# A change to a kernel

A Trainium2 kernel in raw Bass for eight cores. Each change is traced through the code before it is run; then its result is given, and at the end why.

## The inputs

From the reference program:

~~~python
kernel_name = 'mk_decoder_postln_d1_seqx_r8_95b9ea'
~~~

The reference program's inputs, by name, type and shape, before any split over the cores:

~~~text
x: float32 [16, 56, 256]
ctx_2048: float32 [16, 1500, 256]
mask_BxS2_ik0: int32 [16, 1500]
L0_attn_Wq: float32 [256, 256]
L0_attn_bq: float32 [256]
L0_attn_Wk: float32 [256, 128]
L0_attn_bk: float32 [128]
L0_attn_Wv: float32 [256, 128]
L0_attn_bv: float32 [128]
L0_attn_Wo: float32 [256, 256]
L0_attn_bo: float32 [256]
L0_attn_Wr: float32 [256, 16]
L0_attn_br: float32 [16]
L0_xattn_Wq: float32 [256, 256]
L0_xattn_bq: float32 [256]
L0_xattn_Wk: float32 [256, 256]
L0_xattn_bk: float32 [256]
L0_xattn_Wv: float32 [256, 256]
L0_xattn_bv: float32 [256]
L0_xattn_Wo: float32 [256, 256]
L0_xattn_bo: float32 [256]
L0_xattn_ln_gamma: float32 [256]
L0_xattn_ln_beta: float32 [256]
L0_xattn_residual_scale: float32 []
L0_ffn_weight_up: float32 [1024, 256]
L0_ffn_weight_down: float32 [256, 1024]
L0_ffn_norm_weight: float32 [256]
L0_ffn_gamma: float32 [256]
~~~

## The kernel

This version passes the check below. Parts that the changes do not touch are left out, as marked.

~~~python
from contextlib import ExitStack
import numpy as np
import concourse.bass as bass
from concourse import mybir
F32 = mybir.dt.float32
F32R = mybir.dt.float32r
BF16 = mybir.dt.bfloat16
I32 = mybir.dt.int32
ALU = mybir.AluOpType
ACT = mybir.ActivationFunctionType
AX = mybir.AxisListType
CORES = 8
BATCH, SEQ, D = 16, 56, 256
B = BATCH // CORES
CTX = 1500
NH, HD = 16, 16
NKV = 8
HID = 1024
SLOT = 64
KD = D // 128
HB = HID // 128
HG = 4
HN = HID // HG
CT = 125
NT = CTX // CT
NCH = 3
CH = CTX // NCH
TPC = NT // NCH
CHUNKS = B * NCH
PIECES = 2 + TPC
PAIR = 2 * SEQ
HQ = 4 * SEQ
CYCLES = B * NT // 2
RING = 4
PR = 4
CR = 3
# ... lines 37 to 53 stand in the diff
EXP_MIN = float(np.exp(np.float64(-CLIP)))
NEG = -1e30
MAGIC = 1.5 * 2.0 ** 23
QB = 127.0
R_BV1, R_BO1 = 384, 512
R_BO2, R_LNG, R_LNB, R_NW, R_FG, R_LATE = 0, 256, 512, 768, 1024, 1280
K_ID, K_DH, K_COS, K_SIN = 0, 128, 144, 160
C_BQ2, C_BK2, C_BV2, C_BR, C_RS = 176, 178, 180, 182, 183
# ... lines 62 to 74 stand in the diff
            return ctx.enter_context(nc.sbuf_tensor(name, shape, dt))
        def sem(name):
            return ctx.enter_context(nc.semaphore(name))
        SC = ctx.enter_context(nc.psum_tensor("SC", [128, 3, 2, 512], F32))
        A = [ctx.enter_context(nc.psum_tensor(f"A{i}", [128, 512], F32)) for i in range(2)]
        W = [SC[:, 2, i, :] for i in range(2)]
# ... lines 81 to 89 stand in the diff
        rl = sb("rl", [128, R_LATE])
        sgam, lng_rs = (rl[:, r:r + D] for r in (R_FG, R_LNG))
        ones = sb("ones", [128, 128])
        warm_w = sb("warm_w", [128, 128], BF16)
# ... lines 94 to 107 left out
        nbr = sb("nbr", [128, 1])
        rs = sb("rs", [128, 1])
        rs2 = sb("rs2", [128, 1])
        mski = sb("mski", [CT, B * NT], I32)
        mscale = sb("mscale", [CT, B * NT])
        mbias = sb("mbias", [CT, B * NT])
# ... lines 114 to 117 left out
        chi = sb("chi", [128, CS, 2, KD, HC], F32R)
        clo = sb("clo", [128, CS, 2, KD, HC], F32R)
        kst = [sb(f"kst{b}", [128, KD, CTX]) for b in range(B)]
        v2 = [sb(f"v2_{b}", [128, NT, NH // 2, 4, HD]) for b in range(B)]
        with ExitStack() as lent:
            def early(name, shape, dt=F32):
                return lent.enter_context(nc.sbuf_tensor(name, shape, dt))
            first_sb = early("first_sb", [128, F_ALL])
# ... lines 126 to 132 stand in the diff
            re = early("re", [128, D])
            xt = early("xt", [128, D])
            xb = early("xb", [128, D])
            y1 = early("y1", [128, D])[:, :]
            rcos = early("rcos", [128, 384])
            qkr = early("qkr", [128, 384])
            qT = early("qT", [128, 2, 128])
            pe = early("pe", [128, 2 * NKV * SLOT])
            kbd = early("kbd", [128, B, 2, SEQ])
            vbd = early("vbd", [128, 2, NKV, 32])
            pT = early("pT", [128, NKV, 128])
            oT = rcos[:, 0:D].rearrange("p (k n) -> p k n", k=KD)
            x1T = qkr[:, 0:D].rearrange("p (k n) -> p k n", k=KD)
            er = early("er", [SLOT, SLOT])
            sg = [early(f"sg{i}", [SLOT, SEQ + 4]) for i in range(3)]
            m8 = early("m8", [SLOT, 8])
# ... lines 149 to 160 left out
        xTt = first_sb[:, 0:F_QK].rearrange("p (k n) -> p k n", k=KD)
        w1 = first_sb[:, F_QK:F_ALL].rearrange("p (k n) -> p k n", k=KD)
        wv_raw = half0[:, 0:KD * D]
        c0_raw = [half0[:, KD * D:H_ALL].rearrange("p (k n) -> p k n", k=KD), half1[:, :, :]]
# ... lines 165 to 167 left out
        P = [sb(f"P{i}", [CT, NH * SEQ]) for i in range(PR)]
        swapped = sb("swapped", [128, KD, SEQ])
        rec = sb("rec", [128, KD, SEQ])
        num = sb("num", [128, KD, SEQ])
        num_high = sb("num_high", [128, KD, SEQ])
# ... lines 173 to 183 left out
        hT = [c[:, 0:2, :, :, :].rearrange("p c h k n -> p (c h k n)")[:, 0:HID].rearrange("p (k n) -> p k n", k=HB)
              for c in (chi, clo)]
        turned = [A[0], A[1], W[0], S[0]]
# ... lines 187 to 193 stand in the diff
        half_in = [sem(f"half_in{i}") for i in range(2)]
        c_in = [sem(f"c_in{i}") for i in range(CR)]
        wo_in = sem("wo_in")
# ... lines 197 to 203 left out
        set_ones = sem("set_ones")
# ... lines 205 to 220 left out
        qk_ready = sem("qk_ready")
        route_ready = sem("route_ready")
        v1_ready = sem("v1_ready")
        rope_cos = sem("rope_cos")
        rope_sin = sem("rope_sin")
        roped = sem("roped")
        er_ready = sem("er_ready")
# ... lines 228 to 234 stand in the diff
        kbd_ready = sem("kbd_ready")
        s1_dots = sem("s1_dots")
        s1_ready = sem("s1_ready")
        s1_max = sem("s1_max")
        s1_sub = sem("s1_sub")
# ... lines 240 to 256 left out
        y1_rstd = sem("y1_rstd")
        y1_normed = sem("y1_normed")
        x1T_ready = sem("x1T_ready")
# ... lines 260 to 266 stand in the diff
        k_ready = sem("k_ready")
        v_ready = sem("v_ready")
        qbd_ready = [sem(f"qbd_ready{k}") for k in range(KD)]
# ... lines 270 to 289 left out
        hT_ready = sem("hT_ready")
        hThi_ready = sem("hThi_ready")
        hTlo_ready = sem("hTlo_ready")
# ... lines 293 to 300 stand in the diff
        def chunk_in(n):
            return c_in[(n - 1) % CR], 16 * ((n - 1) // CR) + 16
        def raw(n):
            return craw[:, (n - 1) % CR, :, :, :]
# ... lines 305 to 308 left out
        def k_count(i):
            return sum(r < 2 for _, r in ORDER[:i + 1])
        def v_count(i):
            return sum(r >= 2 for _, r in ORDER[:i + 1])
        def hT_group(part, g):
            n = HB // HG
            return hT[part][:, n * g:n * g + n, :].rearrange("p k n -> p (k n)")
        def steps_at(c, cycles):
            return [step for step, cycle in enumerate(cycles) if cycle == c]
        def ternary_part(i, part):
            n = KD * HID // WP
            return (up_raw, down_raw)[i], slice(n * part, n * part + n)
        def at(n, r):
            return ORDER.index((n, r))
        def chunk_end(n):
            return max(at(n, r) for r in range(PIECES)) + 1
        block = ctx.enter_context(nc.Block())
        @block.sync
        def _(sp):
            def chunk(n):
                if n > CR:
                    sp.wait_ge(clo_ready, n - CR)
                sp.dma_start(raw(n), ctx_in[n - 1, :, :, :, :]).then_inc(c_in[(n - 1) % CR], 16)
            sp.dma_start(first_sb[:, :], first).then_inc(first_in, 16)
            sp.dma_start(consts_sb[:, :], consts).then_inc(consts_in, 16)
            sp.dma_start(half0[:, :], values_0).then_inc(half_in[0], 16)
# ... lines 335 to 341 stand in the diff
            sp.dma_start(re[:, :], rows_early[R_BO1:R_BO1 + D].partition_broadcast(128)).then_inc(re_in, 16)
            chunk(3)
            sp.dma_start(wq2[:, :, :], w_q2).then_inc(wq2_in, 16)
            sp.dma_start(mski[:, :], mask).then_inc(mask_in, 16)
            sp.dma_start(up_raw[:, :], w_up).then_inc(up_in, 16)
            sp.dma_start(down_raw[:, :], w_down).then_inc(down_in, 16)
            chunk(4)
            sp.dma_start(rl[:, :], rows_late.partition_broadcast(128)).then_inc(rl_in, 16)
            sp.dma_start(wo2[:, :, :], w_o2).then_inc(wo2_in, 16)
            chunk(5)
            sp.wait_ge(y3_ready, 1)
            sp.dma_start(out[0, :, :], y3[0:SEQ, :]).then_inc(y_out, 16)
            sp.wait_ge(y_out, 16 * B)
# ... lines 355 to 383 stand in the diff
                            rows_g = slice(32 * rg, 32 * rg + 32)
                            mm = te.matmul(S[rg][SLOT * b:SLOT * b + SLOT, PAIR * j:PAIR * j + PAIR],
                                           qT[rows_g, j, SLOT * b:SLOT * b + SLOT], kbd[rows_g, b, :, :],
                                           start=j == 0, stop=False)
                mm.then_inc(s1_dots, 1)
            def masks():
                te.wait_ge(s1_dots, 1)
                te.wait_ge(sel_ready, 1)
                te.wait_ge(negm_ready, 1)
                for j in range(2):
                    for rg in range(4):
                        for e in range(2):
                            for b in range(B):
                                rows_b = slice(32 * b, 32 * b + 32)
                                c = PAIR * j + SEQ * e
                                mm = te.matmul(S[rg][SLOT * b:SLOT * b + SLOT, c:c + SEQ],
                                               sel[rows_b, 4 * rg + 2 * j + e, :], negm[rows_b, :],
# ... lines 401 to 412 stand in the diff
                                mm = te.matmul(o, ones[0:1, 0:SLOT], brow[0:1, R_BV1:R_BO1], start=False, stop=True)
# ... lines 414 to 427 stand in the diff
                    for b in range(B):
                        c = 128 * (g // 4) + SLOT * b
                        mm = te.matmul(S[0][32 * (g % 4):32 * (g % 4) + 32, c:c + SLOT], vbd[:, b, g, :],
                                       pT[:, g, SLOT * b:SLOT * b + SLOT], start=True, stop=True)
                mm.then_inc(oT_ready, 1)
            def turn_reciprocals():
                te.wait_ge(p1_wide, 1)
                for h in range(2):
                    mm = te.matmul(S[2][:, 128 * h:128 * h + 128], st_wide[:, 128 * h:128 * h + 128], ident, start=True, stop=True)
                mm.then_inc(recT_ready, 1)
            def self_project():
                te.wait_ge(wo_in, 16)
                te.wait_ge(oT_copied, 1)
                for k in range(KD):
                    mm = te.matmul(S[1][:, 0:D], oT[:, k, :], wo[:, k, :], start=k == 0, stop=k == KD - 1)
                mm.then_inc(o1_ready, 1)
            def turn_rows():
                te.wait_ge(y1_normed, 1)
                for j in range(KD):
                    mm = te.transpose(S[2][:, 128 * j:128 * j + 128], x1[:, 128 * j:128 * j + 128], ident)
                mm.then_inc(x1T_ready, 1)
            def cross_queries():
                te.wait_ge(wq2_in, 16)
                te.wait_ge(x1T_copied, 1)
                for j in range(KD):
                    for k in range(KD):
                        mm = te.matmul(S[3 - 3 * j][:, 0:128], wq2[:, k, 128 * j:128 * j + 128],
                                       x1T[:, k, :], start=k == 0, stop=k == KD - 1)
                    mm.then_inc(q2_ready, 1)
            products = ((0, 0), (1, 0), (0, 1))
            def bank_free(ring_bank, end=len(ORDER)):
                before = last_piece(ring_bank, end)
                if before is not None:
                    if ORDER[before][1] < 2:
# ... lines 462 to 464 left out
            def product(i, s):
                n, r = ORDER[i]
# ... lines 467 to 469 left out
                if s == 0:
                    bank_free(RINGS[i], i)
                    if n == 0:
                        te.wait_ge(chi0_ready[0], 1)
# ... lines 474 to 480 stand in the diff
                    te.wait_ge(clo0_ready[0], 1)
                    if half == 1:
                        te.wait_ge(clo0_ready[1], 1)
                elif ci == 1:
                    te.wait_ge(clo_ready, n)
                c = (chi, clo)[ci]
                for k in range(KD):
                    first, last = s == 0 and k == 0, s == 2 and k == KD - 1
                    if r < 2:
                        mm = te.matmul(bank[:, 0:CH].rearrange("p (h n) -> p h n", h=2),
                                       wk[wi][:, k, 128 * r:128 * r + 128],
                                       c[:, n % CS, :, k, :], start=first, stop=last)
                    else:
                        at_half = CT * (r % 2)
                        mm = te.matmul(bank[0:CT, 0:D], c[:, n % CS, half, k, at_half:at_half + CT],
                                       wv[wi][:, k, :], start=first, stop=last)
                if s == 2:
                    mm.then_inc(piece_ready, 1)
            def parts(first, last, steps):
                for s in steps:
                    for i in range(first, last):
                        product(i, s)
            def pieces(first, last):
                for i in range(first, last):
                    parts(i, i + 1, range(3))
            def scores(c):
# ... lines 507 to 514 left out
                for h in range(2):
                    for r in range(KD):
                        for rg in range(4):
                            rows_g = slice(32 * rg, 32 * rg + 32)
                            n = HQ * h + PAIR * r
                            mm = te.matmul(S[rg][0:CT, n:n + PAIR], kst[b][rows_g, r, CT * (i + h):CT * (i + h) + CT],
                                           qbd[rows_g, b, r, :, :], start=h == r == 0, stop=h == r == 1)
                mm.then_inc(s2_ready, 1)
            def weigh(t):
# ... lines 524 to 532 left out
                for groups in ((0, 1), (2, 3)) if last else ((0, 1, 2, 3),):
                    if last and groups[0] == 2:
                        te.wait_ge(p2_clip, t + 2)
                    for k in range(KD):
                        for e in range(2):
                            for g in groups:
                                p = 4 * k + g
                                c = HQ * g + PAIR * k + SEQ * e
                                mm = te.matmul(A[b][32 * g:32 * g + 32, SEQ * (2 * k + e):SEQ * (2 * k + e) + SEQ],
                                               v2[b][0:CT, i, p, 2 * e:2 * e + 2, :], P[t % PR][:, c:c + SEQ],
                                               start=i == 0 and k == e == 0, stop=i == NT - 1 and k == e == 1)
                mm.then_inc(pv_done, 1)
            def out_bias():
# ... lines 546 to 548 left out
                te.matmul(A[0][:, 0:D], ones[0:1, :], rl[0:1, R_BO2:R_BO2 + D], start=True, stop=False)
                for k in range(KD):
                    te.matmul(A[0][:, 0:D], spread(kc[:, C_BV2 + k], 1, 128), wo2[:, k, :], start=False, stop=False)
            def out_project():
                te.wait_ge(num_steps, 3)
                te.wait_ge(o2_ready, 1)
                for k in range(KD):
                    mm = te.matmul(A[0][:, 0:D], o2T[:, k, :], wo2[:, k, :], start=False, stop=k == KD - 1)
                mm.then_inc(d3_ready, 1)
            def keep_warm(bank, n):
                for _ in range(n):
                    te.matmul(bank[:, 0:512], warm_w[:, :], spread(warm_w[:, :], 1, 4), start=True, stop=True)
            te.wait_ge(set_warm, 1)
# ... lines 562 to 592 stand in the diff
                    weigh(2 * c - 2)
                    weigh(2 * c - 1)
                pieces(*between(c))
                if c == SUMS_AT:
                    bank_free(3)
                    te.wait_ge(w_abs, 2 * WP)
                    te.matmul(A[1][:, 0:2 * WP], ones[:, :], wsum[:, :, :].rearrange("p i w -> p (i w)"),
                              start=True, stop=True).then_inc(w_sums, 1)
            weigh(B * NT - 2)
            weigh(B * NT - 1)
            out_bias()
            keep_warm(SC[:, 1, 0, :], WARM_OUT)
            out_project()
            keep_warm(SC[:, 1, 0, :], WARM_NORM)
            te.wait_ge(w_ternary, 2 * WP)
            te.wait_ge(xq_ready, 1)
            for k in range(KD):
                te.transpose(W[k][:, 0:128], xn[:, 128 * k:128 * k + 128], ident).then_inc(xqT_ready, 1)
            for g in range(HG):
                for k in range(KD):
                    if g == 0:
                        te.wait_ge(xqT_copied[k], 1)
                    mm = te.matmul(S[g][:, 0:HN], xqT[:, k, :], wup[:, k, HN * g:HN * g + HN], start=k == 0, stop=k == KD - 1)
                mm.then_inc(up_ready, 1)
            def turn(g):
                te.wait_ge(h_ready, g + 1)
                for k in range(HN // 128):
                    mm = te.transpose(turned[g][:, 128 * k:128 * k + 128], th[:, HN * g + 128 * k:HN * g + 128 * k + 128],
                                      ident)
                mm.then_inc(hT_ready, 1)
            def down(g, part):
                te.wait_ge((hThi_ready, hTlo_ready)[part], g + 1)
                for k in range(HB // HG * g, HB // HG * (g + 1)):
                    mm = te.matmul(W[1][:, 0:D], hT[part][:, k, :], wdn[:, k, :],
# ... lines 627 to 635 left out
            mm = down(HG - 1, 1)
            mm.then_inc(dn_ready, 1)
        @block.scalar
        def _(se):
            def split_weights(i):
                hi, r = ((wv[0], wv_raw), (wk[0], wk_raw[:, :]))[i]
                se.wait_ge((half_in[0], wk_in)[i], 16)
                se.copy(hi[:, :, :].rearrange("p k n -> p (k n)"), r).then_inc(whi_ready, 1)
            def self_values(j):
                rows_j = slice(SLOT * j, SLOT * j + SLOT)
# ... lines 646 to 652 stand in the diff
                bank = bank_of(i)
                se.wait_ge(piece_ready, i + 1)
                if r < 2:
                    se.activation(kst[b][:, r, CH * c:CH * c + CH], bank[:, 0:CH], ACT.Identity,
                                  bias=kc[:, C_BK2 + r:C_BK2 + r + 1]).then_inc(k_ready, 1)
                else:
                    se.copy(v2[b][0:CT, TPC * c + r - 2, :, 0:4:3, :],
                            bank[0:CT, 0:D].rearrange("p (g e d) -> p g e d", e=2, d=HD)).then_inc(v_ready, 1)
            def take_pieces(first, last):
                for i in range(first, last):
                    take_piece(i)
# ... lines 664 to 672 stand in the diff
                se.wait_ge(up_in, 16)
                se.activation(wup[:, :, :].rearrange("p k n -> p (k n)")[:, cols], up_raw[:, cols], ACT.Abs,
                              accum_out=wsum[:, 0, part:part + 1]).then_inc(w_abs, 1)
            def self_exponentials(j):
                se.wait_ge(s1_sub, j + 1)
                se.activation(pe4[:, :, j, :], pe4[:, :, j, :], ACT.Exp, scale=SCALE).then_inc(p1_exp, 1)
            def exponentials(t):
# ... lines 680 to 684 left out
                for g in (slice(0, 2), slice(2, 4)) if t == B * NT - 1 else (slice(0, 4),):
                    se.activation(o[:, g, :], S4[0:CT, g, n:n + HQ], ACT.Exp, bias=mbias[:, t:t + 1],
                                  scale=mscale[:, t:t + 1]).then_inc(p2_exp, 1)
            se.dma_start(brow[:, :], rows_early[0:R_BO1].partition_broadcast(1)).then_inc(brow_in, 16)
            se.wait_ge(set_ones, 2)
# ... lines 690 to 742 stand in the diff
            for e, o in enumerate((num, num_high)):
                se.activation(o[:, :, :], blocks[:, e], ACT.Identity, scale=kc[:, C_HALF + e:C_HALF + e + 1])\
                  .then_inc(num_steps, 1)
            se.wait_ge(xqT_ready, 1)
            se.activation(xqT[:, 0, :], W[0][:, 0:128], ACT.Identity, bias=neg_magic[:, :]).then_inc(xqT_copied[0], 1)
            se.wait_ge(s5_ready, 1)
            for g in range(HG):
                se.wait_ge(up_ready, g + 1)
                se.activation(th[:, HN * g:HN * g + HN], S[g][:, 0:HN], ACT.Tanh, scale=s5).then_inc(tanh_ready, 1)
            for g in range(HG):
                se.wait_ge(hT_ready, g + 1)
                se.copy(hT_group(0, g), turned[g][:, 0:HN]).then_inc(hThi_ready, 1)
            se.wait_ge(y3_ready, 1)
            se.dma_start(out[1, :, :], y3[SLOT:SLOT + SEQ, :]).then_inc(y_out, 16)
        @block.gpsimd
        def _(ge):
            ge.memset(ones[:, :], 1.0).then_inc(set_ones, 1)
            ge.memset(neg_half[:, :], -0.5).then_inc(set_ones, 1)
            ge.memset(neg_magic[:, :], -MAGIC).then_inc(set_ones, 1)
            ge.memset(half[:, :], 0.5).then_inc(set_ones, 1)
            ge.memset(v2[0][:, :, :, 1:3, :], 1.0).then_inc(set_den, 1)
            def weights_low(i):
                hi, lo, r = ((wv[0], wv[1], wv_raw), (wk[0], wk[1], wk_raw[:, :]))[i]
                ge.wait_ge(whi_ready, i + 1)
# ... lines 767 to 781 stand in the diff
            ge.tensor_tensor(xb[:, :], xt[:, :], re[:, :], ALU.add).then_inc(xb_ready, 1)
            ge.wait_ge(set_ones, 2)
# ... lines 784 to 789 stand in the diff
                ge.wait_ge(eps_ready, s)
                ge.tensor_tensor(o, of, power[:, :], ALU.pow).then_inc(pow_done, 1)
        @block.vector
# ... lines 793 to 799 stand in the diff
                                 chi[:, n % CS, :, :, :].bitcast(F32), ALU.subtract).then_inc(clo_ready, 1)
            def down_magnitudes(part):
                ve.wait_ge(down_in, 16)
                _, cols = ternary_part(1, part)
                ve.tensor_reduce(wsum[:, 1, part:part + 1], down_raw[:, cols], AX.X, ALU.add,
# ... lines 805 to 811 left out
            def route(part):
                if part == 0:
                    ve.wait_ge(er_ready, 1)
# ... lines 815 to 823 left out
                else:
                    sig_wait()
                    ve.tensor_scalar(negm[:, :], sg[2][:, 0:SEQ], 0.0, NEG, ALU.is_ge, ALU.mult).then_inc(negm_ready, 1)
            def ternary(step):
                i, part = divmod(step, WP)
# ... lines 829 to 846 left out
            ve.memset(sg[0][:, SEQ:SEQ + 4], 2.0).then_inc(set_zero, 1)
            ve.memset(vbd[:, :, :, :], 0.0).then_inc(set_zero, 1)
            ve.wait_ge(consts_in, 16)
            ve.tensor_scalar(nbr[:, :], kc[:, C_BR:C_BR + 1], -1.0, None, ALU.mult).then_inc(set_cols, 1)
            ve.wait_ge(qk_ready, 1)
            q3 = S[2][:, 0:384].rearrange(heads, d=HD)
            r3 = qkr[:, :].rearrange(heads, d=HD)
            for o, i in ((slice(0, 8), slice(8, 16)), (slice(8, 16), slice(0, 8))):
                ve.tensor_tensor(r3[:, :, o], q3[:, :, i], spread(kc[:, K_SIN + o.start:K_SIN + o.stop], 1, 24),
                                 ALU.mult).then_inc(rope_sin, 1)
            ve.tensor_tensor(rcos[:, :].rearrange(heads, d=HD), q3, spread(kc[:, K_COS:K_COS + HD], 1, 24), ALU.mult)\
              .then_inc(rope_cos, 1)
            ve.wait_ge(rope_cos, 1)
# ... lines 860 to 876 stand in the diff
                top = st_max[:, 8 * j:8 * j + 8].rearrange("p (r e) -> p r e", e=2)
                ve.tensor_reduce(top, s3, AX.X, ALU.max).then_inc(s1_max, 1)
                ve.wait_ge(s1_max, j + 1)
                ve.tensor_tensor(pe4[:, :, j, :].rearrange("p (r e) k -> p r e k", e=2), s3, spread(top, 3, SEQ),
# ... lines 881 to 897 stand in the diff
            ve.wait_ge(y1_ready, 1)
            ve.bn_stats(stats1[:, :], y1).then_inc(y1_stats, 1)
            ve.wait_ge(y1_stats, 1)
# ... lines 901 to 907 left out
            ve.wait_ge(y1_rstd, 1)
            ve.tensor_scalar(x1[:, :], y1, mv1[:, 0:1], rstd1[:, :], ALU.subtract, ALU.mult).then_inc(y1_normed, 1)
            ve.wait_ge(mask_read, 1)
# ... lines 911 to 916 stand in the diff
                ve.tensor_scalar(lng_rs, lng_rs, rs[:, :], None, ALU.mult).then_inc(gain_ready, 1)
                ve.tensor_tensor(rs2[:, :], rs[:, :], rs[:, :], ALU.mult).then_inc(gain_ready, 1)
                ve.wait_ge(y1_normed, 1)
                ve.tensor_tensor(x1b[:, :], x1[:, :], rl[:, R_LNB:R_LNB + D], ALU.add).then_inc(x1b_ready, 1)
            def finish(b, part):
                blocks = A[b][:, 0:2 * PAIR].rearrange("p (k e q) -> p e k q", k=KD, e=2)
                low, high = (kc[:, C_HALF + e:C_HALF + e + 1] for e in range(2))
                if part == 0:
# ... lines 925 to 930 left out
                    ve.stream_shuffle(rec[:, :, :], swapped[:, :, :], [(i + HD) % 32 for i in range(32)])\
# ... lines 932 to 943 left out
            for c in range(CYCLES):
                for t in (2 * c, 2 * c + 1):
                    halves = ((0, 2), (2, 4)) if t == B * NT - 1 else ((0, 4),)
                    for i, (g0, g1) in enumerate(halves):
                        ve.wait_ge(p2_exp, t + 1 + i)
                        part = P[t % PR][:, HQ * g0:HQ * g1]
                        ve.tensor_scalar(part, part, EXP_MAX, EXP_MIN, ALU.min, ALU.max).then_inc(p2_clip, 1)
# ... lines 951 to 976 left out
            ve.wait_ge(pv_done, B * NT)
# ... lines 978 to 982 left out
            ve.stream_shuffle(rec[:, :, :], swapped[:, :, :], [(i + HD) % 32 for i in range(32)]).then_inc(den_steps, 1)
# ... lines 984 to 989 left out
            ve.tensor_tensor(o2T[:, :, SLOT:SLOT + SEQ], num[:, :, :], rec[:, :, :], ALU.mult).then_inc(o2_ready, 1)
# ... lines 991 to 1034 left out
            ve.tensor_scalar(x2, x2, mean, rstd3, ALU.subtract, ALU.mult).then_inc(x2_kept, 1)
            for g in range(HG):
                ve.wait_ge(tanh_ready, g + 1)
                units = th[:, HN * g:HN * g + HN]
                ve.scalar_tensor_tensor(units, units, 1.0, S[g][:, 0:HN], ALU.add, ALU.mult).then_inc(h_ready, 1)
# ... lines 1040 to 1056 left out
            ve.tensor_scalar(y3, y3, mv4[:, 0:1], rstd, ALU.subtract, ALU.mult).then_inc(y3_ready, 1)
def kernel(**inputs):
# ... lines 1059 to 1061 left out
    def by_partition(w):
        return w.reshape(-1, 128, w.shape[1]).transpose(1, 0, 2)
    def flat(w):
        return by_partition(w).reshape(128, -1)
    order = np.concatenate([np.arange(HD) + HD * h for j in range(2) for h in range(j, NH, 2)])
    w_r = np.zeros((D, 32), np.float32)
    w_r[:, :NH] = a["L0_attn_Wr"]
    p = np.arange(128)[:, None]
    consts = np.zeros((128, K_ALL), np.float32)
    consts[:, K_ID:K_ID + 128] = p == np.arange(128)
    heads = np.array([4 * rg + 2 * e + j for rg in range(4) for j in range(2) for e in range(2)])
    consts[:, K_DH:K_DH + NH] = p % 32 == heads
    inv_freq = (1.0 / np.float32(1000000.0) ** (np.arange(0, HD, 2, dtype=np.float32) / HD)).astype(np.float32)
    freqs = (np.arange(SEQ, dtype=np.float32)[:, None] * inv_freq).astype(np.float32)
    for b in range(B):
        r = slice(SLOT * b, SLOT * b + SEQ)
        consts[r, K_COS:K_COS + HD] = np.tile(np.cos(freqs), 2)
        consts[r, K_SIN:K_SIN + HD] = np.concatenate([-np.sin(freqs), np.sin(freqs)], 1)
    consts[:, C_BQ2:C_BQ2 + 2] = a["L0_xattn_bq"].reshape(2, 128).T
    consts[:, C_BK2:C_BK2 + 2] = a["L0_xattn_bk"].reshape(2, 128).T
    consts[:, C_BV2:C_BV2 + 2] = a["L0_xattn_bv"].reshape(2, 128).T
    for b in range(B):
        consts[32 * b:32 * b + NH, C_BR] = a["L0_attn_br"]
    consts[:, C_RS] = a["L0_xattn_residual_scale"]
    consts[:, C_HALF:C_HALF + 2] = p // HD % 2 == np.arange(2)
# ... lines 1087 to 1094 stand in the diff
        "w_o2": by_partition(a["L0_xattn_Wo"].T),
        "w_up": flat(a["L0_ffn_weight_up"].T),
        "w_down": flat(a["L0_ffn_weight_down"].T),
        "rows_early": np.concatenate([a["L0_attn_bq"][order], a["L0_attn_bk"], a["L0_attn_bv"], a["L0_attn_bo"]]),
        "rows_late": np.concatenate([a["L0_xattn_bo"], a["L0_xattn_ln_gamma"], a["L0_xattn_ln_beta"],
                                     a["L0_ffn_norm_weight"], a["L0_ffn_gamma"]]),
    }
    shared = {k: np.ascontiguousarray(v) for k, v in shared.items()}
    padded = np.zeros((BATCH, SLOT, D), np.float32)
    padded[:, :SEQ] = a["x"]
    padded = padded.reshape(CORES, B * SLOT, D)
# ... lines 1106 to 1112 stand in the diff
        first = [by_partition(padded[core].T).reshape(128, -1), wq_k]
        values_0 = [flat(a["L0_xattn_Wv"].T), context[core, 0, :, 0].reshape(128, -1)]
        own = {"x": padded[core], "first": np.concatenate(first, 1), "values_0": np.concatenate(values_0, 1),
               "ctx_0b": context[core, 0, :, 1], "ctx_in": context[core, 1:], "mask": mask[core]}
        own = {k: np.ascontiguousarray(v) for k, v in own.items()}
# ... lines 1118 to 1121 left out
    out = nc.dram_tensor("out", (B, SEQ, D), F32, kind="ExternalOutput").ap()
    build(nc, *args, out)
    r = run_bass_kernel_spmd(nc, feeds, core_ids=list(range(CORES)))
    return np.concatenate([r.results[core]["out"] for core in range(CORES)], 0)
~~~

## The check

Each version is built for the chip and then run in the instruction-level simulator with its race detector on. The run must end, and the outputs must be finite and agree with the reference within bounds. A version can fail by a data race, a semaphore race, a deadlock, NaN or inf, wrong values, a read of memory that it has not written, or a refusal by the build. The simulator fills memory that was never written with NaN and refuses most reads of bytes that still belong to an earlier tile. The race detector takes semaphore waits and drains, with what follows from them, as order. Queue order serves between TensorE's matmuls and transposes, except in the row-tile case below; on another engine it does not order a compute instruction's write after an earlier compute instruction's read, whatever the distance. It also counts as data races, when nothing orders them, two engines on one PSUM bank and 32-partition quadrant, reads included; two matmuls from different row tiles of one tiling mode into one bank and quadrant; and two Pool instructions in which different Q7 cores both read or both write the same 16 partitions, the cores being counted from each operand's start partition. A wait on an engine's compute instruction covers its earlier compute instructions. Most reads of SBUF or PSUM bytes last written under another tensor's name are refused, padding included.

## Change 1, to the kernel above

~~~diff
--- before.py
+++ after.py
@@ -37,17 +37,17 @@
 CS = 4
 WP = 4
 HC = CH // 2
-BEFORE = 16
-LATE = (2, 1, 1, 2, 2, 1, 1, 2, 2, 2, 2, 2)
-DOWN_MAGNITUDES = (0, 1, 1, 2)
-HIGHS = {4: 2, 5: 6}
-LOWS = {3: 0, 4: 3, 5: 7}
-SUMS_AT = 3
-TERNARY_AT = (4, 5, 5, 6, 6, 9, 9, 10)
+BEFORE = 13
+LATE = (2, 2, 2, 2, 2, 2, 2, 2, 2, 2, 2, 1)
+UP_MAGNITUDES = (0, 1, 2, 3)
+DOWN_MAGNITUDES = (0, 1, 2, 2)
+LOWS = {4: 1, 5: 3}
+SUMS_AT = 4
+TERNARY_AT = (5, 6, 6, 8, 9, 9, 10, 10)
 FINISH_AT = (7, 8)
-LATE_ROWS_AT = 3
-GAIN_AT = 8
-WARM_FIRST, WARM_LOAD, WARM_OUT, WARM_NORM = 14, 6, 3, 23
+LATE_ROWS_AT = 4
+GAIN_AT = 7
+WARM_FIRST, WARM_TURN, WARM_OUT, WARM_NORM = 5, 2, 3, 23
 SCALE = float(HD) ** -0.5
 CLIP = 50.0
 EXP_MAX = float(np.exp(np.float64(CLIP)))
@@ -62,13 +62,15 @@
 C_HALF, C_BQ2H = 184, 186
 K_ALL = 188
 F_QK, F_ALL = KD * 128, KD * 512
+L_K, L_V = KD * 32, KD * 32 + K_ALL
+L_ALL = L_V + KD * 128
 H_ALL = KD * D + KD * HC
 def spread(ap, axis, n):
     ap = ap.unsqueeze(axis)
     shape = list(ap.shape)
     shape[axis] = n
     return ap.to_broadcast(shape)
-def build(nc, x, first, consts, values_0, ctx_0b, w_k, w_v1, ctx_in, mask, w_o, w_q2, w_o2, w_up, w_down,
+def build(nc, x, first, consts, values_0, ctx_0b, w_k, ctx_in, mask, w_o, w_q2, w_o2, w_up, w_down,
           rows_early, rows_late, out):
     with ExitStack() as ctx:
         def sb(name, shape, dt=F32):
@@ -81,9 +83,10 @@
         ring = [W[0], W[1], A[0], A[1]]
         S = [SC[:, i // 2, i % 2, :] for i in range(4)]
         S4 = SC[:, 0:2, :, :].rearrange("p s a n -> p (s a) n")
-        consts_sb = sb("consts_sb", [128, KD * 32 + K_ALL])
-        w1r = consts_sb[:, 0:KD * 32].rearrange("p (k n) -> p k n", k=KD)
-        kc = consts_sb[:, KD * 32:KD * 32 + K_ALL]
+        consts_sb = sb("consts_sb", [128, L_ALL])
+        w1r = consts_sb[:, 0:L_K].rearrange("p (k n) -> p k n", k=KD)
+        kc = consts_sb[:, L_K:L_V]
+        wv1 = consts_sb[:, L_V:L_ALL].rearrange("p (k n) -> p k n", k=KD)
         ident = kc[:, K_ID:K_ID + 128]
         d2 = kc[:, C_HALF:C_HALF + 2]
         dh = kc[0:SLOT, K_DH:K_DH + 16]
@@ -126,7 +129,6 @@
             half0 = early("half0", [128, H_ALL])
             half1 = early("half1", [128, KD, HC])
             wk_raw = early("wk_raw", [128, KD * D])
-            wv1 = early("wv1", [128, KD, 128])
             brow = early("brow", [1, R_BO1])
             wo = early("wo", [128, KD, D])
             wq2 = early("wq2", [128, KD, D])
@@ -187,7 +189,6 @@
         first_in = sem("first_in")
         consts_in = sem("consts_in")
         brow_in = sem("brow_in")
-        wv1_in = sem("wv1_in")
         wk_in = sem("wk_in")
         re_in = sem("re_in")
         x_in = sem("x_in")
@@ -228,7 +229,7 @@
         sig_steps = sem("sig_steps")
         negm_ready = sem("negm_ready")
         sel_ready = sem("sel_ready")
-        vbd_ready = [sem(f"vbd_ready{j}") for j in range(2)]
+        vbd_ready = sem("vbd_ready")
         qT_ready = sem("qT_ready")
         kT_ready = sem("kT_ready")
         qT_copied = sem("qT_copied")
@@ -260,7 +261,7 @@
         x1T_copied = sem("x1T_copied")
         q2_ready = sem("q2_ready")
         chi0_ready = [sem(f"chi0_ready{h}") for h in range(2)]
-        chi_ready = sem("chi_ready")
+        chi_ready = [sem(f"chi_ready{n}") for n in range(1, CHUNKS)]
         clo0_ready = [sem(f"clo0_ready{h}") for h in range(2)]
         clo_ready = sem("clo_ready")
         piece_ready = sem("piece_ready")
@@ -293,8 +294,9 @@
         dn_ready = sem("dn_ready")
         y3_steps = sem("y3_steps")
         y3_ready = sem("y3_ready")
-        VALUES = range(2, PIECES)
-        ORDER = [(n, r) for n in range(CHUNKS) for r in ((*VALUES, 0, 1) if n < 2 else (0, 1, *VALUES))]
+        ORDER = [(0, 2), (0, 3), (0, 4), (0, 5), (0, 0), (0, 1), (1, 2), (1, 3), (1, 0), (1, 1), (2, 0), (1, 4), (1, 5),
+                 (2, 1), (2, 2), (3, 0), (2, 3), (3, 1), (2, 4), (4, 0), (2, 5), (4, 1), (3, 2), (5, 0), (3, 3),
+                 (5, 1), (3, 4), (3, 5), (4, 2), (4, 3), (4, 4), (4, 5), (5, 2), (5, 3), (5, 4), (5, 5)]
         RINGS = [i % RING if i < BEFORE else i % 2 for i in range(len(ORDER))]
         def between(c):
             return BEFORE + sum(LATE[:c]), BEFORE + sum(LATE[:c + 1])
@@ -335,7 +337,6 @@
             sp.dma_start(half1[:, :, :], ctx_0b).then_inc(half_in[1], 16)
             sp.dma_start(wk_raw[:, :], w_k).then_inc(wk_in, 16)
             chunk(1)
-            sp.dma_start(wv1[:, :, :], w_v1).then_inc(wv1_in, 16)
             chunk(2)
             sp.dma_start(wo[:, :, :], w_o).then_inc(wo_in, 16)
             sp.dma_start(xt[:, :], x).then_inc(x_in, 16)
@@ -355,29 +356,31 @@
         @block.tensor
         def _(te):
             def queries_keys():
+                te.wait_ge(set_ones, 1)
+                te.wait_ge(brow_in, 16)
+                te.matmul(S[2][:, 0:384], ones[0:1, :], brow[0:1, 0:384], start=True, stop=False)
                 te.wait_ge(first_in, 16)
                 for k in range(KD):
-                    te.matmul(S[2][:, 0:384], xTt[:, k, :], w1[:, k, :], start=k == 0, stop=False)
-                te.wait_ge(set_ones, 1)
-                te.wait_ge(brow_in, 16)
-                te.matmul(S[2][:, 0:384], ones[0:1, :], brow[0:1, 0:384], start=False, stop=True).then_inc(qk_ready, 1)
+                    mm = te.matmul(S[2][:, 0:384], xTt[:, k, :], w1[:, k, :], start=False, stop=k == KD - 1)
+                mm.then_inc(qk_ready, 1)
             def route():
                 te.wait_ge(consts_in, 16)
                 for b in range(B):
                     for k in range(KD):
-                        mm = te.matmul(S[3][32 * b:32 * b + 32, 0:SLOT], w1r[:, k, :],
+                        mm = te.matmul(S[0][32 * b:32 * b + 32, 0:SLOT], w1r[:, k, :],
                                        xTt[:, k, SLOT * b:SLOT * b + SLOT], start=k == 0, stop=k == KD - 1)
                 mm.then_inc(route_ready, 1)
             def turn_queries_keys():
+                te.wait_ge(er_ready, 1)
                 te.wait_ge(roped, 1)
                 for j in range(2):
                     mm = te.transpose(S[0][:, 128 * j:128 * j + 128], qkr[:, 128 * j:128 * j + 128], ident)
                 mm.then_inc(qT_ready, 1)
-                te.transpose(S[1][:, 0:128], qkr[:, 256:384], ident).then_inc(kT_ready, 1)
+                te.transpose(S[2][:, 0:128], qkr[:, 256:384], ident).then_inc(kT_ready, 1)
             def self_scores():
                 te.wait_ge(qT_copied, 1)
                 te.wait_ge(kbd_ready, 1)
-                te.wait_ge(er_ready, 1)
+                te.wait_ge(vbd_ready, 2)
                 for j in range(2):
                     for b in range(B):
                         for rg in range(4):
@@ -401,12 +404,10 @@
                                                start=False, stop=j == e == 1)
                 mm.then_inc(s1_ready, 1)
             def self_values():
-                te.wait_ge(wv1_in, 16)
-                te.wait_ge(s1_sub, 2)
                 for b in range(B):
                     for k in range(KD + 1):
                         for j in range(2):
-                            o = S[3 - j][SLOT * j:SLOT * j + SLOT, 128 * b:128 * b + 128]
+                            o = S[3 - 2 * j][SLOT * j:SLOT * j + SLOT, 128 * b:128 * b + 128]
                             if k < KD:
                                 te.matmul(o, xTt[:, k, SLOT * b:SLOT * b + SLOT], wv1[:, k, :], start=k == 0, stop=False)
                             else:
@@ -414,14 +415,13 @@
                 mm.then_inc(v1_ready, 1)
             def turn_exponentials():
                 te.wait_ge(p1_exp, 2)
+                te.wait_ge(s1_sub, 2)
                 for g in range(NKV):
                     mm = te.transpose(S[g // 4][:, 128 * (g % 4):128 * (g % 4) + 128],
                                       pe[:, 128 * g:128 * g + 128], ident)
                     if g % 4 == 3:
                         mm.then_inc(pT_ready, 1)
             def self_products():
-                for j in range(2):
-                    te.wait_ge(vbd_ready[j], 1)
                 te.wait_ge(pTa_copied, 1)
                 te.wait_ge(pTb_copied, 1)
                 for g in range(NKV):
@@ -474,7 +474,7 @@
                         if half == 1:
                             te.wait_ge(chi0_ready[1], 1)
                     else:
-                        te.wait_ge(chi_ready, n)
+                        te.wait_ge(chi_ready[n - 1], 1)
                 if n == 0 and r in (0, 2) and s < 2:
                     te.wait_ge((whi_ready, wlo_ready)[s], 2 - r // 2)
                 if ci == 1 and n == 0:
@@ -562,31 +562,31 @@
             keep_warm(S[0], WARM_FIRST)
             queries_keys()
             route()
-            keep_warm(S[0], WARM_LOAD)
+            self_values()
+            keep_warm(A[1], WARM_TURN)
+            turn_queries_keys()
+            keep_warm(A[1], WARM_TURN)
+            self_scores()
             parts(0, 2, (0,))
-            turn_queries_keys()
             parts(2, 4, (0,))
+            masks()
             parts(0, 4, (1,))
-            self_scores()
-            parts(0, 2, (2,))
-            parts(4, 6, (0,))
-            parts(2, 4, (2,))
-            masks()
-            parts(4, 6, (1, 2))
-            parts(6, 8, range(3))
-            self_values()
+            parts(0, 4, (2,))
+            parts(4, 6, range(2))
             turn_exponentials()
-            parts(8, 10, range(2))
+            parts(4, 6, (2,))
             self_products()
             turn_reciprocals()
-            parts(8, 10, (2,))
+            parts(6, 8, range(2))
+            pieces(8, 9)
+            self_project()
+            pieces(9, 10)
+            parts(6, 8, (2,))
             pieces(10, 11)
-            self_project()
-            pieces(11, 14)
             turn_rows()
-            pieces(14, 15)
+            pieces(11, 12)
             cross_queries()
-            pieces(15, BEFORE)
+            pieces(12, BEFORE)
             for c in range(CYCLES):
                 scores(c)
                 if c > 0:
@@ -646,7 +646,7 @@
                 se.wait_ge(set_zero, 4)
                 se.wait_ge(v1_ready, 1)
                 se.copy(vbd[rows_j, :, :, HD * j:HD * j + HD].rearrange("p b g d -> p (b g) d"),
-                        S[3 - j][rows_j, 0:D].rearrange("p (h d) -> p h d", d=HD)).then_inc(vbd_ready[j], 1)
+                        S[3 - 2 * j][rows_j, 0:D].rearrange("p (h d) -> p h d", d=HD)).then_inc(vbd_ready, 1)
             def take_piece(i):
                 n, r = ORDER[i]
                 b, c = divmod(n, NCH)
@@ -664,9 +664,7 @@
             def split_high(n):
                 arrived, count = chunk_in(n)
                 se.wait_ge(arrived, count)
-                if n >= CS:
-                    se.wait_ge(piece_ready, chunk_end(n - CS))
-                se.copy(chi[:, n % CS, :, :, :], raw(n)).then_inc(chi_ready, 1)
+                se.copy(chi[:, n % CS, :, :, :], raw(n)).then_inc(chi_ready[n - 1], 1)
             def magnitudes(part):
                 n = KD * HID // WP
                 cols = slice(n * part, n * part + n)
@@ -690,53 +688,47 @@
             se.activation(table[:, :], neg_half[:, :], ACT.Exp)
             se.wait_ge(set_cols, 1)
             se.wait_ge(route_ready, 1)
-            se.activation(er[:, :], S[3][0:SLOT, 0:SLOT], ACT.Exp, bias=nbr[0:SLOT, :], scale=-1.0).then_inc(er_ready, 1)
+            se.activation(er[:, :], S[0][0:SLOT, 0:SLOT], ACT.Exp, bias=nbr[0:SLOT, :], scale=-1.0).then_inc(er_ready, 1)
+            for j in range(2):
+                self_values(j)
+            se.wait_ge(qT_ready, 1)
+            se.copy(qT[:, :, :].rearrange("p j n -> p (j n)"), S[0][:, 0:256]).then_inc(qT_copied, 1)
             split_weights(0)
             se.wait_ge(half_in[1], 16)
             se.copy(chi[:, 0, 1, :, :], c0_raw[1]).then_inc(chi0_ready[1], 1)
-            se.wait_ge(qT_ready, 1)
-            se.copy(qT[:, :, :].rearrange("p j n -> p (j n)"), S[0][:, 0:256]).then_inc(qT_copied, 1)
             split_weights(1)
-            split_high(1)
-            take_pieces(0, 4)
-            split_high(2)
+            take_pieces(0, 2)
             self_exponentials(0)
-            take_pieces(4, 5)
+            take_pieces(2, 4)
             self_exponentials(1)
-            take_pieces(5, 6)
-            self_values(1)
             for h, copied in enumerate((pTa_copied, pTb_copied)):
                 se.wait_ge(pT_ready, h + 1)
                 se.copy(pT[:, 4 * h:4 * h + 4, :].rearrange("p g n -> p (g n)"), S[h]).then_inc(copied, 1)
-            take_pieces(6, 8)
+            take_pieces(4, 6)
             se.wait_ge(recT_ready, 1)
             se.copy(recT[:, :], S[2][:, 0:D]).then_inc(recT_copied, 1)
-            take_pieces(8, 10)
+            split_high(2)
+            take_pieces(8, 9)
             split_high(3)
+            take_pieces(9, 10)
+            take_pieces(6, 8)
             take_pieces(10, 11)
-            for part in range(2):
-                magnitudes(part)
-            take_pieces(11, 13)
-            magnitudes(2)
-            take_pieces(13, 14)
             se.wait_ge(x1T_ready, 1)
             se.copy(x1T[:, :, :].rearrange("p j n -> p (j n)"), S[2][:, 0:256]).then_inc(x1T_copied, 1)
-            magnitudes(3)
-            take_pieces(14, 15)
+            take_pieces(11, 12)
             src = S[0][:, 0:128].rearrange("p (b q) -> p b q", b=B)[:, :, 0:SEQ]
             se.wait_ge(q2_ready, 2)
             for e in range(2):
                 se.activation(qbd[:, :, 1, e, :], src, ACT.Identity, bias=kc[:, C_BQ2H + e:C_BQ2H + e + 1],
                               scale=kc[:, C_HALF + e:C_HALF + e + 1]).then_inc(qbd_ready[1], 1)
-            take_pieces(15, BEFORE)
+            take_pieces(12, BEFORE)
             se.wait_ge(set_mask, 2)
             for c in range(CYCLES):
                 exponentials(2 * c)
                 exponentials(2 * c + 1)
                 take_pieces(*between(c))
-                for n in HIGHS:
-                    if HIGHS[n] == c:
-                        split_high(n)
+                for part in steps_at(c, UP_MAGNITUDES):
+                    magnitudes(part)
             blocks = A[1][:, 0:2 * PAIR].rearrange("p (k e q) -> p e k q", k=KD, e=2)
             se.wait_ge(den_steps, 6)
             se.wait_ge(num_steps, 3)
@@ -767,15 +759,23 @@
                 ge.tensor_tensor(lo[:, :, :].rearrange("p k n -> p (k n)"), r,
                                  hi[:, :, :].rearrange("p k n -> p (k n)").bitcast(F32), ALU.subtract)\
                   .then_inc(wlo_ready, 1)
+            def split_high(n):
+                arrived, count = chunk_in(n)
+                ge.wait_ge(arrived, count)
+                if n >= CS:
+                    ge.wait_ge(piece_ready, chunk_end(n - CS))
+                ge.tensor_copy(chi[:, n % CS, :, :, :], raw(n)).then_inc(chi_ready[n - 1], 1)
             ge.wait_ge(consts_in, 16)
             ge.tensor_copy(sel[:, :, :], spread(dh, 2, SLOT)).then_inc(sel_ready, 1)
             ge.wait_ge(half_in[0], 16)
             ge.tensor_copy(chi[:, 0, 0, :, :], c0_raw[0]).then_inc(chi0_ready[0], 1)
             weights_low(0)
             ge.wait_ge(chi0_ready[1], 1)
+            ge.wait_ge(clo0_ready[0], 1)
             ge.tensor_tensor(clo[:, 0, 1, :, :], c0_raw[1], chi[:, 0, 1, :, :].bitcast(F32), ALU.subtract)\
               .then_inc(clo0_ready[1], 1)
             weights_low(1)
+            split_high(1)
             ge.wait_ge(x_in, 16)
             ge.wait_ge(re_in, 16)
             ge.wait_ge(s1_sub, 2)
@@ -784,6 +784,8 @@
             ge.wait_ge(y1_eps, 1)
             ge.tensor_tensor(rstd1[:, :], eps1[:, :], neg_half[:, :], ALU.pow).then_inc(y1_rstd, 1)
             ge.wait_ge(qbd_ready[0], 2)
+            split_high(4)
+            split_high(5)
             ge.memset(v2[1][:, :, :, 1:3, :], 1.0).then_inc(set_den, 1)
             for o, of, power, s in ((rstd, eps, neg_half, 1), (root, eps, half, 2), (scale3, eps, neg_half, 2),
                                     (rstd3, eps3, neg_half, 3), (rstd, eps, neg_half, 4)):
@@ -793,7 +795,7 @@
         def _(ve):
             heads = "p (h d) -> p h d"
             def split_low(n):
-                ve.wait_ge(chi_ready, n)
+                ve.wait_ge(chi_ready[n - 1], 1)
                 if n >= CS:
                     ve.wait_ge(piece_ready, chunk_end(n - CS))
                 ve.tensor_tensor(clo[:, n % CS, :, :, :], raw(n),
@@ -860,17 +862,16 @@
             ve.wait_ge(rope_sin, 2)
             ve.tensor_tensor(qkr[:, :], qkr[:, :], rcos[:, :], ALU.add).then_inc(roped, 1)
             route(0)
-            ve.wait_ge(chi0_ready[0], 1)
-            ve.tensor_tensor(clo[:, 0, 0, :, :], c0_raw[0], chi[:, 0, 0, :, :].bitcast(F32), ALU.subtract)\
-              .then_inc(clo0_ready[0], 1)
             ve.wait_ge(kT_ready, 1)
             ve.tensor_tensor(kbd[:, :, :, :],
-                             spread(S[1][:, 0:128].rearrange("p (b k) -> p b k", b=B)[:, :, 0:SEQ], 2, 2),
+                             spread(S[2][:, 0:128].rearrange("p (b k) -> p b k", b=B)[:, :, 0:SEQ], 2, 2),
                              spread(spread(d2, 1, B), 3, SEQ), ALU.mult).then_inc(kbd_ready, 1)
             ve.wait_ge(set_zero, 3)
             for part in range(1, 6):
                 route(part)
-            split_low(1)
+            ve.wait_ge(chi0_ready[0], 1)
+            ve.tensor_tensor(clo[:, 0, 0, :, :], c0_raw[0], chi[:, 0, 0, :, :].bitcast(F32), ALU.subtract)\
+              .then_inc(clo0_ready[0], 1)
             for j in range(2):
                 ve.wait_ge(s1_ready, 1)
                 s3 = S4[:, :, PAIR * j:PAIR * j + PAIR].rearrange("p r (e k) -> p r e k", e=2)
@@ -881,17 +882,15 @@
                                  ALU.subtract).then_inc(s1_sub, 1)
             ve.wait_ge(p1_exp, 2)
             ve.tensor_reduce(st_sum[:, :], pe3, AX.X, ALU.add).then_inc(p1_sum, 1)
-            ve.wait_ge(v1_ready, 1)
-            ve.tensor_copy(vbd[0:SLOT, :, :, 0:HD].rearrange("p b g d -> p (b g) d"),
-                           S[3][0:SLOT, 0:D].rearrange("p (h d) -> p h d", d=HD)).then_inc(vbd_ready[0], 1)
             ve.wait_ge(p1_sum, 1)
             ve.reciprocal(st_rec[:, :], st_sum[:, :]).then_inc(p1_rec, 1)
             ve.wait_ge(p1_rec, 1)
             ve.tensor_copy(st_wide[:, :].rearrange("p (h d) -> p h d", d=HD), spread(st_rec[:, :], 2, HD)).then_inc(p1_wide, 1)
-            split_low(2)
+            split_low(1)
             ve.wait_ge(oT_ready, 1)
             ve.wait_ge(recT_copied, 1)
             ve.tensor_tensor(rcos[:, 0:D], S[0][:, 0:D], recT[:, :], ALU.mult).then_inc(oT_copied, 1)
+            split_low(2)
             ve.wait_ge(o1_ready, 1)
             ve.wait_ge(xb_ready, 1)
             ve.tensor_tensor(y1, S[1][:, 0:D], xb[:, :], ALU.add).then_inc(y1_ready, 1)
@@ -911,6 +910,7 @@
             ve.tensor_scalar(mbias[:, :], mbias[:, :], CLIP, -CLIP, ALU.mult, ALU.add).then_inc(set_mask, 1)
             ve.tensor_scalar(rs[:, :], kc[:, C_RS:C_RS + 1], 0.0, 0.3, ALU.max, ALU.min).then_inc(set_cols, 1)
             queries()
+            split_low(3)
             def late_rows():
                 ve.wait_ge(rl_in, 16)
                 ve.wait_ge(set_cols, 2)
@@ -1087,8 +1087,7 @@
     consts[:, C_BQ2H:C_BQ2H + 2] = np.where(p // HD % 2 == np.arange(2), a["L0_xattn_bq"].reshape(2, 128).T[:, 1:2], 0)
     wq_k = by_partition(np.concatenate([a["L0_attn_Wq"][:, order], a["L0_attn_Wk"]], 1)).reshape(128, -1)
     shared = {
-        "consts": np.concatenate([flat(w_r), consts], 1),
-        "w_v1": by_partition(a["L0_attn_Wv"]),
+        "consts": np.concatenate([flat(w_r), consts, flat(a["L0_attn_Wv"])], 1),
         "w_k": flat(a["L0_xattn_Wk"].T),
         "w_o": by_partition(a["L0_attn_Wo"]),
         "w_q2": by_partition(a["L0_xattn_Wq"].T),
@@ -1106,7 +1105,7 @@
     context = a["ctx_2048"].reshape(CORES, B, NCH, 2, HC, KD, 128).transpose(0, 1, 2, 6, 3, 5, 4)
     context = context.reshape(CORES, CHUNKS, 128, 2, KD, HC)
     mask = a["mask_BxS2_ik0"].reshape(CORES, B * NT, CT).transpose(0, 2, 1)
-    names = ("x", "first", "consts", "values_0", "ctx_0b", "w_k", "w_v1", "ctx_in", "mask", "w_o", "w_q2", "w_o2", "w_up",
+    names = ("x", "first", "consts", "values_0", "ctx_0b", "w_k", "ctx_in", "mask", "w_o", "w_q2", "w_o2", "w_up",
              "w_down", "rows_early", "rows_late")
     feeds = []
     for core in range(CORES):
~~~

### Trace

1. Hunks in the diff's order.
- Constants: BEFORE 16→13, new LATE, UP_MAGNITUDES added, HIGHS and WARM_LOAD dropped, cycle numbers moved.
- L_K=64, L_V=252, L_ALL=508. `wv1` moves from an early tensor and `w_v1` into `consts_sb`; `wv1_in` goes.
- `vbd_ready` becomes one semaphore and `chi_ready` a list of five. ORDER is a literal list.
- TensorE: bias first in `queries_keys`; route in S[0]; kT in S[2]; v1 in S[3] and S[1], issued early; warm-up in A[1]; new piece schedule.
- ScalarE: both vbd halves, splits 2 and 3, takes in order 8, 9, 6, 7, magnitudes inside the cycles.
- Pool: splits 1, 4, 5, and a wait on `clo0_ready[0]`.
- VectorE: clo0 later, vbd copy gone, `split_low(3)` after `queries()`.
- Host: `flat(a["L0_attn_Wv"])` appended to consts.

2. Constants tensor. The host row is 64 + 188 + 2·128 = 508 columns, equal to L_ALL. `flat` of a [256,128] weight puts k outermost per partition, as `"p (k n) -> p k n"` expects. `route()` waits `consts_in` 16 before `self_values()` on the same queue, `xTt` is covered by `first_in`, and `brow` by `brow_in`. Closed.

3. `queries_keys`. The ones/bias product has start=True and covers S[2][:, 0:384]; both k products have start=False and add to the same columns. `ones` is Pool's first memset, covered by `set_ones` 1. `mm.then_inc(qk_ready, 1)` sits on the last matmul. Values are unchanged.

4. Does anything overwrite the route scores in S[0] before ScalarE reads them? After `route()` the queue writes S[3], S[1] and A[1], then `turn_queries_keys` writes S[0] after `te.wait_ge(er_ready, 1)`. kT goes to S[2], whose VectorE rope readers all precede `roped`. Closed.

5. `self_values`: j=0 writes S[3] rows 0–63, j=1 writes S[1] rows 64–127. Groups b=0 and b=1 share a bank and quadrant, but b=0 has finished when b=1 starts; clearing bits leaves its data, as the Trainium skill's page on PSUM states. ScalarE reads both after `v1_ready`, writing vbd after `set_zero` 4. `self_scores` rewrites all four S banks only after `qT_copied` (S[0]), `kbd_ready` (S[2]) and `vbd_ready` 2 (S[1], S[3]). The later read of vbd in `self_products` sits behind that same wait. The removed per-half waits are replaced.

6. `keep_warm(A[1], 2)` twice: A[1] is ring bank 3. Its first piece is i=3, later on the same queue with start=True. No other engine reads A[1] yet.

7. S banks afterwards. `turn_exponentials` has `s1_sub` 2, so VectorE's reads are over. `self_products` into S[0] waits both pT copies. `self_project` into S[1] waits `oT_copied`, behind both. `turn_rows` into S[2] comes behind `recT_copied` through `oT_copied`. `masks` follows scores from other row tiles, and keeps `te.wait_ge(s1_dots, 1)`. Closed.

8. Piece counts. The completion order is 0–5, 8, 9, 6, 7, 10, 11, 12. `take_piece(8)` waits `piece_ready` 9: is piece 8 among the first nine? The ninth increment is piece 6, so 8 and 9 are done. `take_piece(9)` waits 10, so all of 6–9 are done; takes 6 and 7, waiting 7 and 8, are already covered. All increments come from TensorE, whose matmuls complete in order. No early read.

9. Could that wait for 9 deadlock? TensorE must reach `parts(6, 8, (2,))`. Before it come piece 8 (bank 0, freed by take 4), `self_project` (needs `oT_copied`, whose ScalarE part `recT_copied` precedes take 8) and piece 9 (bank 1, take 5). `clo_ready` 1 comes from `split_low(1)`, placed before VectorE's wait for `oT_ready`, and its high half from Pool after `weights_low(1)`. Piece 10 uses bank 2 and waits for take 6, before which ScalarE needs only count 10, already issued. Closed.

10. `k_ready` and `v_ready` count by kind. Keys are taken 4, 5, 8, 9, 10; values 0–3, 6, 7, 11, 12. Each kind follows ORDER, so `k_count` and `v_count` stay truthful despite 8 and 9 overtaking 6 and 7. Piece 11 waits v_count(7)=6 and piece 12 k_count(8)=3; both are taken earlier.

11. Start-up. Pieces 0–3 step 2 need `clo0_ready[0]`, which VectorE writes after the routes and before `s1_ready`; TensorE has already issued `masks`, so no cycle. `clo0_ready[1]` on Pool needs the ScalarE copy and that VectorE split. ScalarE's takes 0 and 1 precede `self_exponentials(0)`, so banks 0 and 1 free for pieces 4 and 5.

12. ORDER and cycles. 13 + 11·2 + 1 = 36, matching 36 entries with each (n, r) once. Before scores(c) pieces below 13+2c are issued: c=2 needs keys 8, 9; c=4 needs 10, 13 below 21; c=6 needs 15, 17 below 25; c=8 needs 19, 21; c=10 needs 23, 25 below 33. Weights in cycle c also have 13+2c: c=4 uses values 11, 12; c=7 uses 22, 24 below 27; c=11 uses 32, 33 below 35; the last two use 34, 35. No value is late.

13. Chunk slots. `split_high(4)` rewrites slot 0 after count `chunk_end(0)` = 6, exactly pieces 0–5. `split_high(5)` rewrites slot 1 after `chunk_end(1)` = 13, all of 0–12. Do VectorE's reads of chi race? TensorE's step 2 waits `clo0_ready` or `clo_ready`, so piece completion carries those reads. Pool's own read of slot 0 half 1 is carried through `clo0_ready[1]` likewise, not by its queue.

14. Raw ring. `sp.wait_ge(clo_ready, n - CR)` for 4 and 5 waits lows 1 and 2, each after its own `chi_ready`. Chunk 4 waits c_in[0] at 32 and its DMA follows chunk 1's read. Chunk 3 is split in both parts before piece 15; low 4 is at cycle 1, piece 19 at cycle 3; low 5 at cycle 3, piece 23 at cycle 5. One semaphore per chunk removes the mixing of ScalarE and Pool increments.

15. Pool operands: `ge.tensor_copy(chi..., raw(n))` is SBUF to SBUF, the form used for half 0 already, all from partition 0. Pool stays blocked until piece 12, which needs nothing later from Pool. The v2[1] ones are first used at t=12, cycle 7; the `set_den` wait inside `weigh` is left out.

16. Sums. `w_abs` reaches 8 after UP (0,1,2,3) and DOWN (0,1,2,2), before TensorE's wait at cycle 4. `bank_free(3)` refers to piece 11. A[1] next serves weigh(12) in cycle 7; the VectorE reader of the sums and its wait are left out, while ternary work starts at cycle 5. The bodies at GAIN_AT and LATE_ROWS_AT are partly left out; rows (4) still precede gain (7).

17. Space and lent memory. Permanent bytes grow by 1,024 per partition and the early region shrinks by 1,024. The total cannot be formed. Later tensors such as P3 now overlap brow and wo's start; both are read only by TensorE before the cross scores. The wup writes move later, into the cycles.

18. Nothing printed fails. The riskiest access is taking piece 8 before 6 and 7, closed by `se.wait_ge(piece_ready, i + 1)` at 9 covering eight earlier completions. Remaining doubt rests on omitted gain, sums and allocation lines. The forecast is that the version passes.

Verdict before the run: it passes the check (chance of passing: 86 in 100).

### Result

The version passed the check. It also gave the right result on a Trainium2 chip.

## Why change 1 passed

A near version failed with a data race:

~~~text
PsumBankConflict: PSUM bank conflict (core 0): Activation READ(SC) and the earlier PE WRITE(SC) both use PSUM bank 3, partitions 0-31, and nothing orders them: the earlier instruction is PE instruction #31 and engine Activation is only synchronized with PE instructions through #24.
Prior Instruction I-115 :  PE Matmult out=[dt.float32@SC_set+1536:[[3072, 128], [1, 512]]] in=[dt.bfloat16@warm_w_set:[[128, 128], [0, 4], [1, 128]], dt.bfloat16@warm_w_set:[[128, 128], [1, 128]]] start_tensor_calc=True stop_tensor_calc=True tile_size=(128, 128) tile_position=(0, 0) 
[cut]
~~~

From that version to this one:

~~~diff
--- before.py
+++ after.py
@@ -564,7 +564,7 @@
             route()
             self_values()
-            keep_warm(SC[:, 1, 1, :], WARM_TURN)
+            keep_warm(A[1], WARM_TURN)
             turn_queries_keys()
-            keep_warm(SC[:, 1, 1, :], WARM_TURN)
+            keep_warm(A[1], WARM_TURN)
             self_scores()
             parts(0, 2, (0,))
~~~

The tightest place is the early `self_values()`. Its results lie in S[3] and S[1] until ScalarE copies them after `se.wait_ge(v1_ready, 1)`. Until TensorE has met the waits at the head of `self_scores()`, which order it behind those copies, no later TensorE instruction may touch the quadrants of those banks that ScalarE reads.

The version holds because both warm-ups in between use `keep_warm(A[1], WARM_TURN)`. A[1] is ring bank 3. Its first real piece is i=3, and that piece starts with start=True later on the same queue. No other engine reads A[1] before that.

The near version warmed `SC[:, 1, 1, :]`, which is S[3]. Its offset is 3·512 = 1536, the offset in the message, so it is bank 3.

Counted from one, TensorE issues 5 warm-ups, 3 query/key, 4 route and 12 value matmuls, which is 24. This is the point up to which the message says Activation is synchronized. Two warm-ups, three transposes and two more warm-ups end at 31, the instruction named. The Activation read is cut off. It is likely the S[3] copy of `self_values(0)`.

The deciding rule is in the task's check and on the Trainium skill's PSUM page: two engines on one bank and quadrant need an order, reads included. A wait on `v1_ready` orders nothing after its increment.

The trace in hindsight. The forecast was right. Steps 5 and 6 decide it together: S[3] is protected up to the waits of `self_scores()`, and the warm-ups run in a bank that nobody else reads. Step 6 did not say why the bank choice matters, and step 18 called the piece 8 order the riskiest access. That order does hold, with completions 0–5, 8, 9, 6.

Step 17's overlap of P3 with `brow` and `wo` rests on allocation lines left out. Steps 15 and 16 left the `set_den` wait and the reader of the sums open. The result settles these doubts for this version, on the simulator and for the chip's result.

To carry over. When a matmul result is issued earlier and read by another engine only later, check every matmul between its increment and the wait on the reader, dummy warm-ups included, for the same PSUM bank and quadrant.
